# A change to a kernel

A Trainium2 kernel in Tile for eight cores. Each change is traced through the code before it is run; then its result is given, and at the end why.

## The inputs

From the reference program:

~~~python
kernel_name = 'mk_recurrent_d1_jaxref_r2_12dc44'
~~~

The reference program's inputs, by name, type and shape, before any split over the cores:

~~~text
L0_attn_x: bfloat16 [4, 1024, 1024]
L0_attn_qkv_w: bfloat16 [3072, 1024]
L0_attn_qkv_norm_w: bfloat16 [1024]
L0_attn_proj_w: bfloat16 [1024, 1024]
L0_attn_proj_norm_w: bfloat16 [1024]
L0_attn_norm_w: bfloat16 [1024]
L0_attn_s: bfloat16 [16]
L0_ffn_weight: bfloat16 [1024, 1024]
L0_ffn_bias: bfloat16 [1024]
~~~

## The kernel

This version passes the check below.

~~~python
import concourse.bass as bass
from concourse import mybir
from concourse.libnrt import (
    PhysicalAddress,
    get_dma_mask_from_physical,
    logical_to_physical_core_id,
)
from concourse.kernels.custom_comms.operand import DstId, remote_transfer
from concourse.masks import make_identity
F32 = mybir.dt.float32
BF = mybir.dt.bfloat16
U16 = mybir.dt.uint16
ALU = mybir.AluOpType
AF = mybir.ActivationFunctionType
AX = mybir.AxisListType
ET = mybir.EngineType
EPS32 = 1.1920928955078125e-07
NSTEP = 8
def input_shard_spec():
    hg = ("core_b", "hbm")
    return {
        "L0_attn_x": ("core_a", None, None),
        "L0_attn_proj_w": (hg, None),
        "L0_attn_norm_w": (hg,),
        "L0_attn_proj_norm_w": (hg,),
        "L0_attn_s": (hg,),
        "L0_ffn_weight": (hg, None),
        "L0_ffn_bias": (hg,),
    }
def _peers(arm):
    first = arm.logical - arm.logical % 8
    phys = [
        logical_to_physical_core_id(first + r, arm.node_id_4, trn_type="TRN2")
        for r in range(8)
    ]
    return arm.logical % 8, phys
def _split(me, dsts, total):
    per, taken, out = total // len(dsts), 0, {}
    for d in sorted(dsts, key=lambda d: bin(get_dma_mask_from_physical(me, d)).count("1")):
        free = get_dma_mask_from_physical(me, d) & ~taken
        mine = [e for e in range(16) if free >> e & 1][:per]
        assert len(mine) == per
        out[d] = sum(1 << e for e in mine)
        taken |= out[d]
    return [out[d] for d in dsts]
def kernel(tc, ins, outs):
    with tc.manual_schedule():
        _body(tc, ins, outs)
def _body(tc, ins, outs):
    nc = tc.nc
    x = ins["L0_attn_x"]
    qkv_w = ins["L0_attn_qkv_w"]
    proj_w = ins["L0_attn_proj_w"]
    ffn_w = ins["L0_ffn_weight"]
    out = outs[0]
    V, S, G, T = nc.vector, nc.scalar, nc.gpsimd, nc.tensor
    pools = []
    def pool(**kw):
        p = tc.tile_pool(**kw)
        pools.append(p)
        return p.__enter__()
    const = pool(name="const", bufs=1)
    wpool = pool(name="wpool", bufs=1)
    xin = pool(name="xin", bufs=1)
    hpool = pool(name="hpool", bufs=2)
    small = pool(name="small", bufs=4)
    zpool = pool(name="zpool", bufs=4)
    wkeep = pool(name="wkeep", bufs=1)
    wtmp_cm = tc.tile_pool(name="wtmp", bufs=1)
    wtmp = wtmp_cm.__enter__()
    psM = pool(name="psM", bufs=4, space=bass.MemoryType.PSUM)
    psS = pool(name="psS", bufs=2, space=bass.MemoryType.PSUM)
    psO = pool(name="psO", bufs=1, space=bass.MemoryType.PSUM)
    def sb(shape, dt=F32, name=None):
        return const.tile(shape, dt, name=name)
    wh = [[wtmp.tile([128, 1024], BF, name="wh%d_%d" % (j, i)) for i in range(2)] for j in range(3)]
    wn = {j: wkeep.tile([128, 2, 1024], BF, name="wn%d" % j) for j in (3, 4)}
    ffn_v = ffn_w[:, :].rearrange("(a p) d -> p a d", p=128)
    nc.scalar.dma_start(out=wn[3][:, 0, :], in_=ffn_v[:, 0, :])
    s_row = sb([1, 4], BF, "s_row")
    nc.scalar.dma_start(out=s_row[:], in_=ins["L0_attn_s"][:].unsqueeze(0))
    vec = sb([12, 128], BF, "vec")
    bias_bc = sb([128, 256], BF, "bias_bc")
    pid = nc.sync.partition_id()
    hg, bg = pid % 4, pid // 4
    xt = {}
    def load_x(rnd, bb):
        t = xin.tile([128, 1024], BF, name="xt%d" % bb)
        nc.sync.dma_start(out=t[:], in_=x[bb, bass.ds(hg * 128 + rnd * 512, 128), :])
        xt[rnd, bb] = t
    row0, row1 = hg * 256 + bg * 128, hg * 256 - bg * 128 + 128
    def load_qkv(j, i):
        row = row1 + j * 1024 if i else row0 + j * 1024
        nc.sync.dma_start(out=wh[j][i][:], in_=qkv_w[bass.ds(row, 128), :])
    load_x(0, 0)
    nc.sync.dma_start(out=wn[3][:, 1, :], in_=ffn_v[:, 1, :])
    load_x(0, 1)
    for j in range(3):
        load_qkv(j, 0)
    nc.sync.dma_start(out=vec[0:8, :], in_=ins["L0_attn_qkv_norm_w"][:].rearrange("(k p) -> k p", p=128))
    nc.sync.dma_start(out=vec[8:10, :], in_=ins["L0_attn_norm_w"][:].rearrange("(k p) -> k p", p=128))
    nc.sync.dma_start(out=vec[10:12, :], in_=ins["L0_attn_proj_norm_w"][:].rearrange("(k p) -> k p", p=128))
    nc.sync.dma_start(out=bias_bc[:], in_=ins["L0_ffn_bias"][:].partition_broadcast(128))
    bg_v = nc.vector.partition_id() // 4
    bg_s = nc.scalar.partition_id() // 4
    ones = sb([128, 128], F32, "ones")
    V.memset(ones[:], 1.0)
    onesb = sb([128, 128], BF, "onesb")
    V.memset(onesb[:], 1.0)
    mhalf = sb([128, 4], F32, "mhalf")
    V.memset(mhalf[:], -0.5)
    ident = sb([128, 128], BF, "ident")
    make_identity(nc, ident[:])
    iota_t = sb([128, 128], F32, "iota_t")
    G.iota(iota_t[:], pattern=[[1, 128]], base=0, channel_multiplier=0, allow_small_or_imprecise_dtypes=True)
    diff = sb([128, 128], F32, "diff")
    G.iota(diff[:], pattern=[[1, 128]], base=0, channel_multiplier=-1, allow_small_or_imprecise_dtypes=True)
    rev = sb([128, 1], F32, "rev")
    G.iota(rev[:], pattern=[[1, 1]], base=128, channel_multiplier=-1, allow_small_or_imprecise_dtypes=True)
    V.tensor_scalar(out=diff[:], in0=diff[:], scalar1=0.0, scalar2=None, op0=ALU.max)
    QB, VP, SB = [], [], []
    for i in range(2):
        t = sb([128, 2, 2, 2, 128], BF, "QB%d" % i)
        G.memset(t[:], 0.0)
        QB.append(t)
        t = sb([128, 2, 4, 128], BF, "VP%d" % i)
        G.memset(t[:], 0.0)
        VP.append(t)
        t = sb([128, 2, 2, 128], BF, "SB%d" % i)
        G.memset(t[:], 0.0)
        SB.append(t)
    S32 = [sb([128, 2, 2, 64], F32, "S32_%d" % i) for i in range(2)]
    mall = [sb([1, 8, 2], F32, "mall%d" % i) for i in range(3)]
    hT = [[wpool.tile([128, 1028], BF, name="hT%d_%d" % (c, bb)) for bb in range(2)] for c in range(NSTEP)]
    LAST = NSTEP - 1
    yall = [sb([128, 4, 520], BF, "yall%d" % c) for c in range(LAST)]
    yl = [sb([128, 4, 264], BF, "yl%d" % bb) for bb in range(2)]
    dpool = pool(name="dpool", bufs=1, space=bass.MemoryType.DRAM)
    obuf = [dpool.tile([4, 128, 1024], BF, name="obuf%d" % c) for c in range(LAST)]
    ol = [sb([128, 8, 256], BF, "ol%d" % bb) for bb in range(2)]
    groups = [list(range(8))]
    nsem = [3, 4, NSTEP + 1, NSTEP + 1, 7]
    col = tc.collective(
        replica_groups=groups, sems=sum(nsem),
        shared_outs=[t[:] for t in mall] + [t[:] for h in hT for t in h] + [t[:] for t in yall + yl + obuf + ol])
    cc = col.__enter__()
    free_sems = list(cc.sems)
    def take(n):
        r = free_sems[:n]
        del free_sems[:n]
        return r
    sem_m = take(3)
    sem_h = [take(2) for rnd in range(2)]
    sem_y = take(NSTEP + 1)
    sem_o = take(NSTEP + 1)
    slots = {"m": take(1), "h": take(2), "y": take(2), "o": take(2)}
    unsettled = {}
    def slot_of(key):
        (kind, i) = key
        ring = slots[kind]
        for k in [k for k in unsettled if k[0] == kind and (k[1] - i) % len(ring) == 0]:
            settle(k)
        return ring[i % len(ring)]
    def sent(key, slot, n, src):
        unsettled[key] = (slot, n, src)
    def settle(key):
        if key in unsettled:
            slot, n, src = unsettled.pop(key)
            cc.wait_inc(slot, n, acquire_for_writing=[src], block_collective=True)
    def mean_send(i, src):
        slot = slot_of(("m", i))
        for arm in tc.SwitchCoreId([ET.Pool], n=256):
            r, phys = _peers(arm)
            tr = []
            for d, m in zip(phys, _split(phys[r], phys, 16)):
                pa = PhysicalAddress.from_phys(d)
                tr.append(remote_transfer(dst_ids=[DstId(rid=pa.rid, pnc=pa.pnc)], dma_engine_mask=m,
                                          remote_sem=sem_m[i].sem, src=src, dst=mall[i][:, r, :]))
            cc.remote_dma_fused(tr, local_sem=slot)
        sent(("m", i), slot, 16, src)
        cc.wait_inc(sem_m[i], 16, acquire=[mall[i][:]])
    def group_send(key, src, dst_of, sem):
        slot = slot_of(key)
        for arm in tc.SwitchCoreId([ET.Pool], n=256):
            r, phys = _peers(arm)
            me, g0 = phys[r], r - r % 4
            dsts = phys[g0:g0 + 4]
            tr = []
            for d, m in zip(dsts, _split(me, dsts, 16)):
                pa = PhysicalAddress.from_phys(d)
                tr.append(remote_transfer(dst_ids=[DstId(rid=pa.rid, pnc=pa.pnc)], dma_engine_mask=m,
                                          remote_sem=sem.sem, src=src, dst=dst_of(r % 4)))
            cc.remote_dma_fused(tr, local_sem=slot)
        sent(key, slot, 16, src)
    def ln_stats(rnd, bb):
        st = small.tile([128, 2, 6], F32, name="st")
        for i in range(2):
            V.bn_stats(out=st[:, i, :], in_=xt[rnd, bb][:, i * 512:(i + 1) * 512])
        mv = small.tile([128, 2], F32, name="mv")
        V.bn_aggr(out=mv[:], in_=st[:])
        return (mv, *ln_tail(mv[:, 1:2], 1.0))
    def ln_tail(var, scale):
        a = small.tile([128, 2], F32, name="xa")
        V.tensor_scalar(out=a[:, 0:1], in0=var, scalar1=(1.0 + EPS32) * scale, scalar2=EPS32 * 1e-5, op0=ALU.mult, op1=ALU.add)
        V.tensor_scalar(out=a[:, 1:2], in0=var, scalar1=scale, scalar2=1e-5, op0=ALU.mult, op1=ALU.add)
        ap = small.tile([128, 2], F32, name="xap")
        G.tensor_tensor(out=ap[:], in0=a[:], in1=mhalf[:, 0:2], op=ALU.pow)
        return a, ap
    def ln_sum_act(rnd, bb):
        xv = xt[rnd, bb]
        mv = small.tile([128, 2], F32, name="mv")
        sums = small.tile([128, 2], F32, name="xsum")
        junk = new_z()
        jv = junk[:, 0:4, :].rearrange("p k f -> p (k f)")
        S.activation(out=jv, in_=xv[:], func=AF.Copy, accum_out=sums[:, 0:1])
        V.tensor_scalar(out=mv[:, 0:1], in0=sums[:, 0:1], scalar1=1.0 / 1024, scalar2=None, op0=ALU.mult)
        V.tensor_scalar(out=mv[:, 1:2], in0=sums[:, 0:1], scalar1=-1.0 / 1024, scalar2=None, op0=ALU.mult)
        S.activation(out=jv, in_=xv[:], func=AF.Square, bias=mv[:, 1:2], accum_out=sums[:, 1:2])
        return mv, sums
    def ln_ratio(stats, hs, part):
        mv, a, ap = stats
        if part == 0:
            ic = small.tile([128, 2], F32, name="xic")
            V.tensor_scalar(out=ic[:, 0:1], in0=ap[:, 1:2], scalar1=a[:, 0:1], scalar2=ap[:, 0:1], op0=ALU.mult, op1=ALU.mult)
            V.memset(hs[:, 1026:1028], 0.0)
            st_ic[0] = ic
        else:
            ic = st_ic[0]
            V.tensor_copy(out=hs[:, 1024:1025], in_=ic[:, 0:1])
            V.tensor_tensor(out=hs[:, 1025:1026], in0=ic[:, 0:1], in1=hs[:, 1024:1025], op=ALU.subtract)
    st_ic = {}
    def ln_apply(rnd, bb, stats, late=False):
        mv, a, ap = stats
        h = hpool.tile([128, 1024], BF, name="h")
        V.tensor_scalar(out=h[:], in0=xt[rnd, bb][:], scalar1=mv[:, 0:1], scalar2=ap[:, 0:1],
                        op0=ALU.subtract, op1=ALU.mult)
        hs = hpool.tile([128, 1028], BF, name="hsend")
        if not late:
            ln_ratio(stats, hs, 0)
            ln_ratio(stats, hs, 1)
        return h, hs
    def h_transpose(h):
        ps = psM.tile([128, 8, 128], BF, name="psT", tag="mm")
        for k in range(8):
            T.transpose(ps[:, k, :], h[:, k * 128:(k + 1) * 128], ident[:])
        return ps
    def send_h(rnd, bb, hs):
        group_send(("h", 2 * rnd + bb), hs[:], lambda g: hT[g + 4 * rnd][bb][:], sem_h[rnd][bb])
        cc.wait_inc(sem_h[rnd][bb], 16, acquire=[hT[g + 4 * rnd][bb][:] for g in range(4)])
    wq = wpool.tile([128, 8, 256], BF, name="wq")
    wkv = wpool.tile([128, 8, 512], BF, name="wkv")
    wf = wpool.tile([128, 8, 256], BF, name="wf")
    wp = wpool.tile([128, 8, 256], BF, name="wp")
    wT = [wq[:], wkv[:, :, 0:256], wkv[:, :, 256:512], wf[:], wp[:]]
    wabs = {}
    def w_and(j):
        t = wkeep.tile([128, 1024], BF, name="wabs", bufs=3)
        src = wh[j][0][:] if j < 3 else wn[j][:, bass.ds(bg_v, 1), :].rearrange("p a d -> p (a d)")
        V.tensor_scalar(out=t[:].bitcast(U16), in0=src.bitcast(U16), scalar1=0x7FFF, scalar2=None, op0=ALU.bitwise_and)
        wabs[j] = t
    def w_sum(j, dst):
        for i in range(8):
            T.matmul(dst, lhsT=wabs[j][:, i * 128:(i + 1) * 128], rhs=onesb[:, 0:1], start=i == 0, stop=i == 7)
    def w_tr(j, a):
        ps = psM.tile([128, 8, 128], BF, name="psT", tag="mm")
        for k in range(8):
            src = wh[j][a] if j < 3 else wn[j][:, a, :]
            T.transpose(ps[:, k, :], src[:, k * 128:(k + 1) * 128], ident[:])
        return ps
    def w_ev(j, a, ps, eng):
        dst = wT[j][:, :, a * 128:(a + 1) * 128]
        if eng is S:
            S.copy(out=dst, in_=ps[:])
        else:
            V.tensor_copy(out=dst, in_=ps[:])
    def z_act(z, w, inv):
        S.activation(out=z, in_=w, func=AF.Copy, scale=inv, bias=192.0)
    def z_dve(z, w, inv):
        V.tensor_scalar(out=z, in0=w, scalar1=inv, scalar2=192.0, op0=ALU.mult, op1=ALU.add)
    def z_low(z):
        V.tensor_scalar(out=z, in0=z, scalar1=-192.0, scalar2=-1.0, op0=ALU.add, op1=ALU.max)
    def z_high(w, z):
        V.tensor_scalar(out=w, in0=z, scalar1=1.0, scalar2=None, op0=ALU.min)
    def z_high_nw(w, z, nw):
        for k in range(8):
            V.tensor_scalar(out=w[:, k, :], in0=z[:, k, :], scalar1=1.0, scalar2=nw[:, k:k + 1], op0=ALU.min, op1=ALU.mult)
    def new_z():
        return zpool.tile([128, 8, 256], BF, name="z")
    def mean_in(i, lo):
        T.matmul(pacc[:, lo:lo + 16], lhsT=ones[0:1, :], rhs=mall[i][:].rearrange("p r f -> p (r f)"), start=True, stop=True)
        tot = sb([128, 2], F32, "tot%d" % i)
        V.tensor_reduce(out=tot[:], in_=pacc[:, lo:lo + 16].rearrange("p (r f) -> p f r", f=2), axis=AX.X, op=ALU.add)
        return tot
    st = {}
    def warm(n):
        for i in range(n):
            T.matmul(cps[:, 1, :, :].rearrange("p b t -> p (b t)"), lhsT=onesb[:], rhs=wf[:, 0, :], start=True, stop=True)
    def htv(c, bb, k):
        return hT[c][bb][:, k * 128:(k + 1) * 128]
    def new_mm():
        return psM.tile([128, 2, 256], F32, name="mm", tag="mm")
    def qk_mm(c, j, ps, bb):
        for p in range(2):
            for k in range(8):
                T.matmul(ps[:, p, bb * 128:(bb + 1) * 128], lhsT=wT[j][:, k, p * 128:(p + 1) * 128],
                         rhs=htv(c, bb, k), start=k == 0, stop=k == 7)
    def q_ev(c, ps):
        qb = QB[c % 2]
        pv = ps[:].rearrange("q p (b t) -> q (p b) t", b=2)
        qv = qb[:].rearrange("q p b h t -> q (p b) h t")
        V.tensor_copy(out=qv[0:64, :, 0, :], in_=pv[0:64])
        S.copy(out=qv[64:128, :, 1, :], in_=pv[64:128])
        ql = work.tile([128, 2, 2, 128], BF, name="ql")
        V.tensor_tensor(out=ql[:], in0=ps[:].rearrange("q p (b t) -> q p b t", b=2),
                        in1=lamq[:].unsqueeze(2).to_broadcast([128, 2, 2, 128]), op=ALU.mult)
        st["ql", c] = ql
    def k_ev(c, ps):
        kt = work.tile([128, 2, 256], BF, name="kt")
        S.copy(out=kt[:], in_=ps[:])
        st["kt", c] = kt
    def tok_mm(c, j, ps, bb):
        for k in range(8):
            T.matmul(ps[:, bb, :], lhsT=htv(c, bb, k), rhs=wT[j][:, k, :], start=k == 0, stop=k == 7)
    def v_ev(c, ps):
        vp = VP[c % 2]
        vv = bass.AP(vp.tensor, vp[:].offset, [vp[:].ap[0], [256, 4], [192, 2], [1, 64]])
        S.copy(out=vv, in_=ps[:].rearrange("q b (p h e) -> q (b p) h e", p=2, h=2))
    def scores(c):
        last = c == NSTEP - 1
        qb, kt = QB[c % 2], st["kt", c]
        sps = []
        for bb in range(2):
            ps = psS.tile([128, 4, 128], F32, name="sc")
            for p in range(2):
                T.matmul(ps[:, 2 * p:2 * p + 2, :], lhsT=kt[:, p, bb * 128:(bb + 1) * 128],
                         rhs=qb[:, p, bb, :, :], start=True, stop=True)
            sps.append(ps)
        if not last:
            kps = psM.tile([128, 8, 128], BF, name="psT", tag="mm")
            for bb in range(2):
                for p in range(2):
                    T.transpose(kps[:, bb * 2 + p, :], kt[:, p, bb * 128:(bb + 1) * 128], ident[:])
        st["pr"] = []
        for bb in range(2):
            pm = work.tile([128, 4, 128], BF, name="pm", bufs=3)
            V.tensor_tensor(out=pm[:], in0=sps[bb][:], in1=mask[:], op=ALU.mult)
            st["pr"].append(pm)
        if not last:
            kr = work.tile([128, 2, 4, 64], BF, name="kr")
            V.tensor_tensor(out=kr[:], in0=kps[:, 0:4, :].rearrange("q (b p) (h d) -> q b (p h) d", b=2, h=2),
                            in1=lamr[:].unsqueeze(1).unsqueeze(3).to_broadcast([128, 2, 4, 64]), op=ALU.mult)
            st["kr"] = kr
    def ops_mm(c):
        pr, vp, ql, sbd = st["pr"], VP[c % 2], st["ql", c], SB[(c + 1) % 2]
        if c < LAST:
            ops = st["ops"] = psO.tile([128, 2, 2, 128], F32, name="ops")
            dst = [[ops[:, p, bb, :] for p in range(2)] for bb in range(2)]
        else:
            for bb in range(2):
                st["ops", bb] = psO.tile([128, 2, 128], F32, name=("ops", "kvps")[bb])
            dst = [[st["ops", bb][:, p, :] for p in range(2)] for bb in range(2)]
        for bb in range(2):
            for p in range(2):
                for h in range(2):
                    T.matmul(dst[bb][p], lhsT=vp[:, bb, 2 * p + h, :], rhs=pr[bb][:, 2 * p + h, :],
                             start=h == 0, stop=(h == 1 and c == 0))
                if c > 0:
                    T.matmul(dst[bb][p], lhsT=sbd[:, bb, p, :], rhs=ql[:, p, bb, :], start=False, stop=True)
    def kv_mm(c):
        vp, kr = VP[c % 2], st["kr"]
        kvp = psO.tile([128, 2, 2, 128], F32, name="kvps")
        for bb in range(2):
            for p in range(2):
                rhs = bass.AP(vp.tensor, vp[:].offset + bb * 512 + p * 256, [vp[:].ap[0], [192, 2], [1, 64]])
                T.matmul(kvp[:, bb, p, :], lhsT=kr[:, bb, 2 * p:2 * p + 2, :].rearrange("q h d -> q (h d)"),
                         rhs=rhs, start=True, stop=True)
        st["kvp"] = kvp
    def y_scale(c):
        ops = st["ops"]
        ysend = work.tile([128, 520], BF, name="ysend", bufs=4)
        sq = work.tile([128, 2, 2, 128], BF, name="sq")
        S.activation(out=sq[:], in_=ops[:], func=AF.Square)
        for p in range(2):
            V.tensor_scalar(out=ysend[:, p * 256:(p + 1) * 256], in0=ops[:, p, :, :].rearrange("q b t -> q (b t)"),
                            scalar1=nwy[:, p:p + 1], scalar2=None, op0=ALU.mult)
        st["ysend"], st["sq"] = ysend, sq
    def y_scale_last(bb):
        ops = st["ops", bb]
        ysend = work.tile([128, 264], BF, name="ysl", bufs=2)
        sq = work.tile([128, 2, 128], BF, name="sql", bufs=2)
        S.activation(out=sq[:], in_=ops[:], func=AF.Square)
        for p in range(2):
            V.tensor_scalar(out=ysend[:, p * 128:(p + 1) * 128], in0=ops[:, p, :],
                            scalar1=nwy[:, p:p + 1], scalar2=None, op0=ALU.mult)
        return ysend, sq
    def stats_last(bb, ysend, sq):
        sps = psS.tile([128, 2], F32, name="sc")
        for p in range(2):
            T.matmul(sps[:], lhsT=sq[:, p, :], rhs=stw[:, p, :], start=p == 0, stop=p == 1)
        V.tensor_copy(out=ysend[:, 256:258], in_=sps[:])
        V.tensor_tensor(out=ysend[:, 258:260], in0=sps[:], in1=ysend[:, 256:258], op=ALU.subtract)
        V.memset(ysend[:, 260:264], 0.0)
        i = LAST + bb
        group_send(("y", i), ysend[:], lambda g: yl[bb][:, g, :], sem_y[i])
        cc.wait_inc(sem_y[i], 16, acquire=[yl[bb][:]])
    def kv_add(c):
        s_new, kvp = S32[c % 2], st["kvp"]
        for hh in range(2):
            sl = slice(64 * hh, 64 * hh + 64)
            kvs = kvp[sl, :, :, 64 * hh:64 * hh + 64]
            if c == 0:
                V.tensor_copy(out=s_new[sl], in_=kvs)
            else:
                V.tensor_tensor(out=s_new[sl], in0=kvs, in1=st["dec"][sl], op=ALU.add)
    def kv_post(c):
        s_new, sb_new = S32[c % 2], SB[c % 2]
        for hh in range(2):
            sl = slice(64 * hh, 64 * hh + 64)
            G.tensor_copy(out=sb_new[sl, :, :, 64 * hh:64 * hh + 64], in_=s_new[sl])
        dec = small.tile([128, 2, 2, 64], F32, name="dec", bufs=2)
        G.tensor_tensor(out=dec[:], in0=s_new[:], in1=lamT[:].unsqueeze(1).unsqueeze(3).to_broadcast([128, 2, 2, 64]),
                        op=ALU.mult)
        st["dec"] = dec
    def stats_mm(c):
        sq = st["sq"]
        sps = psS.tile([128, 2, 2], F32, name="sc")
        for bb in range(2):
            for p in range(2):
                T.matmul(sps[:, bb, :], lhsT=sq[:, p, bb, :], rhs=stw[:, p, :], start=p == 0, stop=p == 1)
        spf = sps[:].rearrange("q b s -> q (b s)")
        ysend = st["ysend"]
        V.tensor_copy(out=ysend[:, 512:516], in_=spf)
        V.tensor_tensor(out=ysend[:, 516:520], in0=spf, in1=ysend[:, 512:516], op=ALU.subtract)
    def send_y(c):
        group_send(("y", c), st["ysend"][:], lambda g: yall[c][:, g, :], sem_y[c])
        cc.wait_inc(sem_y[c], 16, acquire=[yall[c][:]])
    gs = {}
    fs_of = {}
    def ffn_fs(c, eng):
        fs = small.tile([128, 2], F32, name="fs", bufs=6)
        for bb in range(2):
            eng.tensor_tensor(out=fs[:, bb:bb + 1], in0=hT[c][bb][:, 1024:1025], in1=hT[c][bb][:, 1025:1026], op=ALU.add)
        eng.tensor_tensor(out=fs[:], in0=fs[:], in1=meff[:, 1:2].to_broadcast([128, 2]), op=ALU.mult)
        return fs
    def ffn_ev(c, ps):
        fs = fs_of.pop(c) if c in fs_of else ffn_fs(c, V)
        zf = work.tile([128, 2, 256], F32, name="zf")
        for bb in range(2):
            V.scalar_tensor_tensor(out=zf[:, bb, :], in0=ps[:, bb, :], scalar=fs[:, bb:bb + 1], in1=bias_bc[:],
                                   op0=ALU.mult, op1=ALU.add)
        g = work.tile([128, 2, 256], BF, name="g", bufs=6)
        S.activation(out=g[:], in_=zf[:], func=AF.Silu)
        gs[c] = g
    def rr_chain(c, ya, lo, nb, scaled=True):
        ss = small.tile([128, 2 * nb], F32, name="ss%d" % nb)
        V.tensor_reduce(out=ss[:], in_=ya[:, :, lo:lo + 4 * nb].rearrange("q g (l f) -> q f g l", l=2), axis=AX.XY, op=ALU.add)
        sv_ = ss[:].rearrange("q (b s) -> q b s", s=2)
        r1 = small.tile([128, nb], F32, name="r1%d" % nb)
        V.tensor_scalar(out=r1[:], in0=sv_[:, :, 0], scalar1=cst[:, 2:3], scalar2=1e-6 * EPS32, op0=ALU.mult, op1=ALU.add)
        r2 = small.tile([128, nb], F32, name="r2%d" % nb)
        V.scalar_tensor_tensor(out=r2[:], in0=sv_[:, :, 1], scalar=cst[:, 0:1], in1=r1[:], op0=ALU.mult, op1=ALU.add)
        G.tensor_tensor(out=r2[:], in0=r2[:], in1=mhalf[:, 0:nb], op=ALU.pow)
        if not scaled:
            return r2
        rr = small.tile([128, nb], F32, name="rr%d" % nb)
        G.tensor_tensor(out=rr[:], in0=r2[:], in1=cst[:, 1:2].to_broadcast([128, nb]), op=ALU.mult)
        return rr
    def proj_mm(c, bb, ps):
        ya = yall[c]
        for j in range(8):
            o = (j % 2) * 256 + bb * 128
            T.matmul(ps[:, bb, :], lhsT=ya[:, j // 2, o:o + 128], rhs=wT[4][:, j, :], start=j == 0, stop=j == 7)
    def proj_ev(c, ps, rr):
        g = gs[c]
        tmp = work.tile([128, 2, 256], BF, name="tmp")
        for bb in range(2):
            V.scalar_tensor_tensor(out=tmp[:, bb, :], in0=ps[:, bb, :], scalar=rr[:, bb:bb + 1], in1=g[:, bb, :],
                                   op0=ALU.mult, op1=ALU.mult)
        ob = work.tile([128, 2, 256], BF, name="ob", bufs=4)
        V.tensor_tensor(out=ob[:], in0=tmp[:], in1=xs[:, :, c, :], op=ALU.add)
        return ob
    def send_o(c, ob):
        slot = slot_of(("o", c))
        for arm in tc.SwitchCoreId([ET.Pool, ET.SP], n=256):
            r, phys = _peers(arm)
            pa = PhysicalAddress.from_phys(phys[0])
            (m,) = _split(phys[r], [phys[0]], 8)
            g0 = (r % 4) * 256
            cc.remote_dma_fused([remote_transfer(
                dst_ids=[DstId(rid=pa.rid, pnc=pa.pnc)], dma_engine_mask=m, remote_sem=sem_o[c].sem, src=ob[:],
                dst=obuf[c][2 * (r // 4):2 * (r // 4) + 2, :, g0:g0 + 256].rearrange("b p f -> p b f"))], local_sem=slot)
            if r == 0:
                cc.wait_inc(sem_o[c], 64, acquire=[obuf[c][:]])
                nc.sync.dma_start(out=out[:, c * 128:(c + 1) * 128, :], in_=obuf[c][:])
        sent(("o", c), slot, 8, ob[:])
    def out_last(bb, gl):
        c = LAST
        rr = rr_chain(c, yl[bb], 256, 1, False)
        ps = new_mm()
        for j in range(8):
            o = (j % 2) * 128
            T.matmul(ps[:, 0, :], lhsT=yl[bb][:, j // 2, o:o + 128], rhs=wT[4][:, j, :], start=j == 0, stop=j == 7)
        tmp = work.tile([128, 256], BF, name="tmpl")
        V.scalar_tensor_tensor(out=tmp[:], in0=ps[:, 0, :], scalar=rr[:, 0:1], in1=gl[:, bb, :], op0=ALU.mult, op1=ALU.mult)
        ob = work.tile([128, 256], BF, name="obl")
        V.tensor_tensor(out=ob[:], in0=tmp[:], in1=xs[:, bb, c, :], op=ALU.add)
        i = LAST + bb
        slot = slot_of(("o", i))
        for arm in tc.SwitchCoreId([ET.Pool, ET.SP], n=256):
            r, phys = _peers(arm)
            pa = PhysicalAddress.from_phys(phys[0])
            (m,) = _split(phys[r], [phys[0]], 8)
            cc.remote_dma_fused([remote_transfer(
                dst_ids=[DstId(rid=pa.rid, pnc=pa.pnc)], dma_engine_mask=m, remote_sem=sem_o[i].sem, src=ob[:],
                dst=ol[bb][:, r, :])], local_sem=slot)
            if r == 0:
                cc.wait_inc(sem_o[i], 64, acquire=[ol[bb][:]])
                for bg in range(2):
                    nc.sync.dma_start(
                        out=out[2 * bg + bb, c * 128:(c + 1) * 128, :].rearrange("p (h f) -> p h f", h=4),
                        in_=ol[bb][:, 4 * bg:4 * bg + 4, :])
        sent(("o", i), slot, 8, ob[:])
    def proj_scale():
        tot = mean_in(2, 64)
        V.tensor_scalar(out=meff[:, 2:3], in0=tot[:, 0:1], scalar1=1.0 / (1024 * 1024), scalar2=1e-5, op0=ALU.mult, op1=ALU.max)
        V.reciprocal(out=minv[:, 2:3], in_=meff[:, 2:3])
    def proj_tr():
        zp = new_z()
        st["zp"] = zp
        for a in range(2):
            z_act(zp[:, :, a * 128:(a + 1) * 128], w_tr(4, a)[:], minv[:, 2:3])
    def proj_quant():
        zp = st["zp"]
        z_low(zp[:, :, 0:256])
        z_high(wp[:], zp[:, :, 0:256])
        m3 = sb([128, 1], F32, "m3")
        V.tensor_scalar(out=m3[:], in0=meff[:, 0:1], scalar1=meff[:, 0:1], scalar2=meff[:, 0:1], op0=ALU.mult, op1=ALU.mult)
        V.tensor_scalar(out=cst[:, 0:1], in0=m3[:], scalar1=m3[:, 0:1], scalar2=1.0 / (64 * 1024), op0=ALU.mult, op1=ALU.mult)
        V.tensor_scalar(out=cst[:, 1:2], in0=m3[:], scalar1=meff[:, 2:3], scalar2=0.125, op0=ALU.mult, op1=ALU.mult)
        V.tensor_scalar(out=cst[:, 2:3], in0=cst[:, 0:1], scalar1=EPS32, scalar2=None, op0=ALU.mult)
    cps = psO.tile([128, 2, 2, 128], F32, name="ops")
    T.matmul(cps[:, 0, 0, 0:4], lhsT=onesb[0:1, :], rhs=s_row[:], start=True, stop=True)
    s_neg = sb([128, 4], F32, "s_neg")
    V.tensor_scalar(out=s_neg[:], in0=cps[:, 0, 0, 0:4], scalar1=-1.0, scalar2=None, op0=ALU.mult)
    sc_neg = sb([128, 2], F32, "sc_neg")
    sv = s_neg[:].rearrange("p (a b) -> p a b", b=2)
    V.tensor_copy(out=sc_neg[0:64, :], in_=sv[0:64, :, 0])
    V.tensor_copy(out=sc_neg[64:128, :], in_=sv[64:128, :, 1])
    lamq = sb([128, 2, 128], BF, "lamq")
    lamT = sb([128, 2], F32, "lamT")
    mask = sb([128, 4, 128], F32, "mask")
    lamr = sb([128, 4], F32, "lamr")
    pacc = psO.tile([128, 512], F32, name="kvps")
    meff = sb([128, 3], F32, "meff")
    minv = sb([128, 3], F32, "minv")
    msend = [sb([1, 2], F32, "msend%d" % i) for i in range(3)]
    part = sb([128, 8], F32, "part")
    for t in msend:
        V.memset(t[:], 0.0)
    f0 = w_tr(3, 0)
    w_ev(3, 0, f0, S)
    stx = small.tile([128, 2, 6], F32, name="st")
    for i in range(2):
        V.bn_stats(out=stx[:, i, :], in_=xt[0, 0][:, i * 512:(i + 1) * 512])
    w_and(3)
    mvx = small.tile([128, 2], F32, name="mv")
    V.bn_aggr(out=mvx[:], in_=stx[:])
    st00 = (mvx, *ln_tail(mvx[:, 1:2], 1.0))
    f1 = w_tr(3, 1)
    w_ev(3, 1, f1, S)
    w_sum(3, pacc[:, 3:4])
    V.tensor_copy(out=part[:, 3:4], in_=pacc[:, 3:4])
    T.matmul(cps[0:1, 0, 1, 8:9], lhsT=part[:, 3:4], rhs=ones[:, 0:1], start=True, stop=True)
    V.tensor_copy(out=msend[1][:, 0:1], in_=cps[0:1, 0, 1, 8:9])
    mean_send(1, msend[1][:])
    h00, hs00 = ln_apply(0, 0, st00, late=True)
    qa = w_tr(0, 0)
    hp = h_transpose(h00)
    ln_ratio(st00, hs00, 0)
    w_and(0)
    mv1, sum1 = ln_sum_act(0, 1)
    w_and(1)
    ln_ratio(st00, hs00, 1)
    w_and(2)
    V.tensor_copy(out=hs00[:, 0:1024], in_=hp[:].rearrange("p k t -> p (k t)"))
    send_h(0, 0, hs00)
    w_sum(0, pacc[:, 0:1])
    w_sum(1, pacc[:, 1:2])
    w_sum(2, pacc[:, 2:3])
    V.tensor_copy(out=part[:, 0:3], in_=pacc[:, 0:3])
    T.matmul(cps[0:1, 0, 1, 0:3], lhsT=ones[:, 0:1], rhs=part[:, 0:3], start=True, stop=True)
    a1, ap1 = ln_tail(sum1[:, 1:2], 1.0 / 1024)
    V.tensor_reduce(out=msend[0][:, 0:1], in_=cps[0:1, 0, 1, 0:3], axis=AX.X, op=ALU.add)
    mean_send(0, msend[0][:])
    totF = mean_in(1, 32)
    V.tensor_scalar(out=meff[:, 1:2], in0=totF[:, 0:1], scalar1=1.0 / (1024 * 1024), scalar2=None, op0=ALU.mult)
    V.tensor_scalar(out=minv[:, 1:2], in0=meff[:, 1:2], scalar1=1e-10, scalar2=None, op0=ALU.add)
    V.reciprocal(out=minv[:, 1:2], in_=minv[:, 1:2])
    ka = w_tr(1, 0)
    va = w_tr(2, 0)
    h01, hs01 = ln_apply(0, 1, (mv1, a1, ap1), late=True)
    z = new_z()
    zf_ = z[:]
    z_dve(zf_, wf[:], minv[:, 1:2])
    ln_ratio((mv1, a1, ap1), hs01, 0)
    z_low(zf_)
    ln_ratio((mv1, a1, ap1), hs01, 1)
    z_high(wf[:], zf_)
    for h in range(4):
        S.activation(out=mask[:, h, :], in_=diff[:], func=AF.Exp, scale=s_neg[:, h:h + 1])
    warm(2)
    hp = h_transpose(h01)
    S.copy(out=hs01[:, 0:1024], in_=hp[:].rearrange("p k t -> p (k t)"))
    send_h(0, 1, hs01)
    for p in range(2):
        S.activation(out=lamq[:, p, :], in_=iota_t[:], func=AF.Exp, scale=sc_neg[:, p:p + 1])
    S.activation(out=lamT[:], in_=sc_neg[:], func=AF.Exp, scale=128.0)
    S.activation(out=lamr[:], in_=s_neg[:], func=AF.Exp, scale=rev[:, 0:1])
    G.affine_select(out=mask[:], in_=mask[:], pattern=[[0, 4], [1, 128]], compare_op=ALU.is_ge,
                    fill=0.0, base=0, channel_multiplier=-1)
    vps = psS.tile([128, 12], BF, name="sc")
    T.transpose(vps[:], vec[:], ident[0:12, 0:12])
    vcol = sb([128, 12], F32, "vcol")
    V.tensor_copy(out=vcol[:], in_=vps[:])
    nwq32, nwo32 = vcol[:, 0:8], vcol[:, 8:10]
    stw = sb([128, 2, 2], BF, "stw")
    G.memset(stw[:], 1.0)
    G.tensor_tensor(out=stw[:, :, 1], in0=nwo32, in1=nwo32, op=ALU.mult)
    nwy = sb([128, 2], F32, "nwy")
    G.tensor_tensor(out=nwy[:], in0=nwo32, in1=vcol[:, 10:12], op=ALU.mult)
    cst = sb([128, 4], F32, "cst")
    gate = sb([1, 4], BF, "gate")
    nc.sync.dma_start(out=gate[:, 0:2], in_=hs00[0:1, 0:2])
    load_qkv(0, 1)
    load_qkv(1, 1)
    load_qkv(2, 1)
    nc.sync.dma_start(out=gate[:, 2:4], in_=hs01[0:1, 0:2])
    nc.sync.dma_start(out=wn[4][:], in_=proj_w[:, :].rearrange("(a p) d -> p a d", p=128))
    load_x(1, 1)
    load_x(1, 0)
    xs = wpool.tile([128, 2, NSTEP, 256], BF, name="xs")
    for bb in range(2):
        nc.sync.dma_start(out=xs[:, bb, :, :],
                          in_=x[bb].rearrange("(c p) d -> p c d", p=128)[:, :, bass.ds(hg * 256, 256)])
    def z_of(z, j, i, ps, eng):
        bgr = bg_s if eng is S else bg_v
        lo = bgr * -128 + 128 if i else bgr * 128
        dst = z[:, :, bass.ds(lo, 128)]
        if eng is S:
            z_act(dst, ps[:], minv[:, 0:1])
        else:
            z_dve(dst, ps[:], minv[:, 0:1])
    psf = {}
    warm(2)
    totA = mean_in(0, 16)
    V.tensor_scalar(out=meff[:, 0:1], in0=totA[:, 0:1], scalar1=1.0 / (3072 * 1024), scalar2=1e-5, op0=ALU.mult, op1=ALU.max)
    V.reciprocal(out=minv[:, 0:1], in_=meff[:, 0:1])
    zq, zk, zv = new_z(), new_z(), new_z()
    z_of(zq, 0, 0, qa, S)
    warm(2)
    z_of(zk, 1, 0, ka, S)
    qb = w_tr(0, 1)
    z_of(zq, 0, 1, qb, S)
    z_low(zq[:])
    z_high_nw(wq[:], zq[:], nwq32)
    psf[0] = psS.tile([128, 2, 256], F32, name="sc")
    tok_mm(0, 3, psf[0], 0)
    z_of(zv, 2, 0, va, S)
    kb = w_tr(1, 1)
    z_of(zk, 1, 1, kb, S)
    psf[1] = psS.tile([128, 2, 256], F32, name="sc")
    tok_mm(1, 3, psf[1], 0)
    vb = w_tr(2, 1)
    z_of(zv, 2, 1, vb, S)
    w_and(4)
    z_low(zk[:])
    z_high_nw(wT[1], zk[:], nwq32)
    psf[2] = new_mm()
    tok_mm(2, 3, psf[2], 0)
    psf[3] = new_mm()
    tok_mm(3, 3, psf[3], 0)
    early = 4
    for c in range(early):
        fs_of[c] = ffn_fs(c, G)
    tok_mm(0, 3, psf[0], 1)
    w_sum(4, pacc[:, 4:5])
    V.tensor_copy(out=part[:, 4:5], in_=pacc[:, 4:5])
    tok_mm(1, 3, psf[1], 1)
    T.matmul(cps[0:1, 0, 1, 9:10], lhsT=part[:, 4:5], rhs=ones[:, 0:1], start=True, stop=True)
    V.tensor_copy(out=msend[2][:, 0:1], in_=cps[0:1, 0, 1, 9:10])
    mean_send(2, msend[2][:])
    z_low(zv[:])
    z_high_nw(wT[2], zv[:], nwq32)
    tok_mm(2, 3, psf[2], 1)
    tok_mm(3, 3, psf[3], 1)
    stx = {}
    for bb in (1, 0):
        mvx, smx = ln_sum_act(1, bb)
        stx[bb] = (mvx, *ln_tail(smx[:, 1:2], 1.0 / 1024))
    wtmp_cm.__exit__(None, None, None)
    work = pool(name="work", bufs=2, reuse_waits="tile")
    psq = new_mm()
    qk_mm(0, 0, psq, 0)
    qk_mm(0, 0, psq, 1)
    ffn_ev(0, psf[0])
    q_ev(0, psq)
    ffn_ev(1, psf[1])
    for c in range(NSTEP):
        last = c == LAST
        psk = new_mm()
        qk_mm(c, 1, psk, 0)
        qk_mm(c, 1, psk, 1)
        k_ev(c, psk)
        if last:
            rr = rr_chain(c - 1, yall[c - 1], 512, 2)
            psp = new_mm()
            proj_mm(c - 1, 0, psp)
            proj_mm(c - 1, 1, psp)
        psv = new_mm()
        tok_mm(c, 2, psv, 0)
        tok_mm(c, 2, psv, 1)
        v_ev(c, psv)
        if c == 0:
            ffn_ev(2, psf[2])
            ffn_ev(3, psf[3])
            proj_scale()
        if last:
            send_o(c - 1, proj_ev(c - 1, psp, rr))
        scores(c)
        if c == 0:
            proj_tr()
            psq = new_mm()
            qk_mm(1, 0, psq, 0)
        elif c < early:
            psq = new_mm()
            qk_mm(c + 1, 0, psq, 0)
            qk_mm(c + 1, 0, psq, 1)
            rr = rr_chain(c - 1, yall[c - 1], 512, 2)
        elif last:
            psf[c] = new_mm()
            tok_mm(c, 3, psf[c], 0)
        else:
            psf[c] = new_mm()
            tok_mm(c, 3, psf[c], 0)
            tok_mm(c, 3, psf[c], 1)
            ffn_ev(c, psf[c])
            rr = rr_chain(c - 1, yall[c - 1], 512, 2)
        ops_mm(c)
        if last:
            yy = [y_scale_last(bb) for bb in range(2)]
            for bb in range(2):
                stats_last(bb, *yy[bb])
            tok_mm(c, 3, psf[c], 1)
            ffn_ev(c, psf[c])
            gl = work.tile([128, 2, 256], BF, name="gl", bufs=1)
            V.tensor_scalar(out=gl[:], in0=gs[c][:], scalar1=cst[:, 1:2], scalar2=None, op0=ALU.mult)
            out_last(0, gl)
            out_last(1, gl)
            break
        kv_mm(c)
        y_scale(c)
        kv_add(c)
        if c == 0:
            qk_mm(1, 0, psq, 1)
        elif c < early:
            psp = new_mm()
            proj_mm(c - 1, 0, psp)
        else:
            psq = new_mm()
            qk_mm(c + 1, 0, psq, 0)
        stats_mm(c)
        send_y(c)
        if c >= early:
            qk_mm(c + 1, 0, psq, 1)
        q_ev(c + 1, psq)
        if 0 < c < early:
            proj_mm(c - 1, 1, psp)
        if c < 2:
            h, hs = ln_apply(1, 1 - c, stx[1 - c])
            hp = h_transpose(h)
            S.copy(out=hs[:, 0:1024], in_=hp[:].rearrange("p k t -> p (k t)"))
        if c >= early:
            psp = new_mm()
            proj_mm(c - 1, 0, psp)
            proj_mm(c - 1, 1, psp)
        kv_post(c)
        if c > 0:
            ob = proj_ev(c - 1, psp, rr)
        if c < 2:
            send_h(1, 1 - c, hs)
        if c > 0:
            send_o(c - 1, ob)
        if c == 0:
            proj_quant()
    for key in list(unsettled):
        settle(key)
    col.__exit__(None, None, None)
    for p in reversed(pools):
        p.__exit__(None, None, None)
~~~

## The check

Each version is built for the chip and then run in the instruction-level simulator with its race detector on. The run must end, and the outputs must be finite and agree with the reference within bounds. A version can fail by a data race, a semaphore race, a deadlock, NaN or inf, wrong values, a read of memory that it has not written, or a refusal by the build. The simulator fills memory that was never written with NaN and refuses most reads of bytes that still belong to an earlier tile. Tile gives a tile its slot at its first write; tiles of one tag take their slots in the order in which the code first writes them, while other ready work may be reordered; a deadlock over slots is found when the kernel is built. The race detector takes semaphore waits and drains, with what follows from them, as order. Queue order serves between TensorE's matmuls and transposes, except in the row-tile case below; on another engine it does not order a compute instruction's write after an earlier compute instruction's read, whatever the distance. It also counts as data races, when nothing orders them, two engines on one PSUM bank and 32-partition quadrant, reads included; two matmuls from different row tiles of one tiling mode into one bank and quadrant; and two Pool instructions in which different Q7 cores both read or both write the same 16 partitions, the cores being counted from each operand's start partition. A wait on an engine's compute instruction covers its earlier compute instructions. Most reads of SBUF or PSUM bytes last written under another tensor's name are refused, padding included.

## Change 1, to the kernel above

~~~diff
--- before.py
+++ after.py
@@ -199,24 +199,24 @@
         mv = small.tile([128, 2], F32, name="mv")
         V.bn_aggr(out=mv[:], in_=st[:])
         return (mv, *ln_tail(mv[:, 1:2], 1.0))
-    def ln_tail(var, scale):
+    def ln_tail(var, scale, eng=V):
         a = small.tile([128, 2], F32, name="xa")
-        V.tensor_scalar(out=a[:, 0:1], in0=var, scalar1=(1.0 + EPS32) * scale, scalar2=EPS32 * 1e-5, op0=ALU.mult, op1=ALU.add)
-        V.tensor_scalar(out=a[:, 1:2], in0=var, scalar1=scale, scalar2=1e-5, op0=ALU.mult, op1=ALU.add)
+        eng.tensor_scalar(out=a[:, 0:1], in0=var, scalar1=(1.0 + EPS32) * scale, scalar2=EPS32 * 1e-5, op0=ALU.mult, op1=ALU.add)
+        eng.tensor_scalar(out=a[:, 1:2], in0=var, scalar1=scale, scalar2=1e-5, op0=ALU.mult, op1=ALU.add)
         ap = small.tile([128, 2], F32, name="xap")
         G.tensor_tensor(out=ap[:], in0=a[:], in1=mhalf[:, 0:2], op=ALU.pow)
         return a, ap
-    def ln_sum_act(rnd, bb):
+    def ln_sum_act(rnd, bb, eng):
         xv = xt[rnd, bb]
         mv = small.tile([128, 2], F32, name="mv")
         sums = small.tile([128, 2], F32, name="xsum")
-        junk = new_z()
-        jv = junk[:, 0:4, :].rearrange("p k f -> p (k f)")
+        jv = new_z()[:, 0:4, :].rearrange("p k f -> p (k f)")
         S.activation(out=jv, in_=xv[:], func=AF.Copy, accum_out=sums[:, 0:1])
-        V.tensor_scalar(out=mv[:, 0:1], in0=sums[:, 0:1], scalar1=1.0 / 1024, scalar2=None, op0=ALU.mult)
-        V.tensor_scalar(out=mv[:, 1:2], in0=sums[:, 0:1], scalar1=-1.0 / 1024, scalar2=None, op0=ALU.mult)
-        S.activation(out=jv, in_=xv[:], func=AF.Square, bias=mv[:, 1:2], accum_out=sums[:, 1:2])
-        return mv, sums
+        eng.tensor_scalar(out=mv[:, 0:1], in0=sums[:, 0:1], scalar1=1.0 / 1024, scalar2=None, op0=ALU.mult)
+        eng.tensor_scalar(out=mv[:, 1:2], in0=sums[:, 0:1], scalar1=-1.0 / 1024, scalar2=None, op0=ALU.mult)
+        return mv, sums, jv
+    def ln_sq_act(rnd, bb, mv, sums, jv):
+        S.activation(out=jv, in_=xt[rnd, bb][:], func=AF.Square, bias=mv[:, 1:2], accum_out=sums[:, 1:2])
     def ln_ratio(stats, hs, part):
         mv, a, ap = stats
         if part == 0:
@@ -294,7 +294,7 @@
     st = {}
     def warm(n):
         for i in range(n):
-            T.matmul(cps[:, 1, :, :].rearrange("p b t -> p (b t)"), lhsT=onesb[:], rhs=wf[:, 0, :], start=True, stop=True)
+            T.matmul(cps[:, 1, :, :].rearrange("p b t -> p (b t)"), lhsT=onesb[:], rhs=wn[3][:, 0, 0:256], start=True, stop=True)
     def htv(c, bb, k):
         return hT[c][bb][:, k * 128:(k + 1) * 128]
     def new_mm():
@@ -578,7 +578,8 @@
     hp = h_transpose(h00)
     ln_ratio(st00, hs00, 0)
     w_and(0)
-    mv1, sum1 = ln_sum_act(0, 1)
+    mv1, sum1, jv = ln_sum_act(0, 1, V)
+    ln_sq_act(0, 1, mv1, sum1, jv)
     w_and(1)
     ln_ratio(st00, hs00, 1)
     w_and(2)
@@ -674,17 +675,17 @@
     z_of(zv, 2, 1, vb, S)
     w_and(4)
     z_low(zk[:])
-    z_high_nw(wT[1], zk[:], nwq32)
     psf[2] = new_mm()
     tok_mm(2, 3, psf[2], 0)
     psf[3] = new_mm()
     tok_mm(3, 3, psf[3], 0)
+    w_sum(4, pacc[:, 4:5])
+    V.tensor_copy(out=part[:, 4:5], in_=pacc[:, 4:5])
+    z_high_nw(wT[1], zk[:], nwq32)
     early = 4
     for c in range(early):
         fs_of[c] = ffn_fs(c, G)
     tok_mm(0, 3, psf[0], 1)
-    w_sum(4, pacc[:, 4:5])
-    V.tensor_copy(out=part[:, 4:5], in_=pacc[:, 4:5])
     tok_mm(1, 3, psf[1], 1)
     T.matmul(cps[0:1, 0, 1, 9:10], lhsT=part[:, 4:5], rhs=ones[:, 0:1], start=True, stop=True)
     V.tensor_copy(out=msend[2][:, 0:1], in_=cps[0:1, 0, 1, 9:10])
@@ -694,9 +695,10 @@
     tok_mm(2, 3, psf[2], 1)
     tok_mm(3, 3, psf[3], 1)
     stx = {}
+    sums = {bb: ln_sum_act(1, bb, G) for bb in (1, 0)}
     for bb in (1, 0):
-        mvx, smx = ln_sum_act(1, bb)
-        stx[bb] = (mvx, *ln_tail(smx[:, 1:2], 1.0 / 1024))
+        ln_sq_act(1, bb, *sums[bb])
+        stx[bb] = (sums[bb][0], *ln_tail(sums[bb][1][:, 1:2], 1.0 / 1024, G))
     wtmp_cm.__exit__(None, None, None)
     work = pool(name="work", bufs=2, reuse_waits="tile")
     psq = new_mm()
@@ -745,6 +747,8 @@
             tok_mm(c, 3, psf[c], 1)
             ffn_ev(c, psf[c])
             rr = rr_chain(c - 1, yall[c - 1], 512, 2)
+        if c < 2:
+            h, hs = ln_apply(1, 1 - c, stx[1 - c])
         ops_mm(c)
         if last:
             yy = [y_scale_last(bb) for bb in range(2)]
@@ -776,7 +780,6 @@
         if 0 < c < early:
             proj_mm(c - 1, 1, psp)
         if c < 2:
-            h, hs = ln_apply(1, 1 - c, stx[1 - c])
             hp = h_transpose(h)
             S.copy(out=hs[:, 0:1024], in_=hp[:].rearrange("p k t -> p (k t)"))
         if c >= early:
~~~

### Trace

1. The hunks in order.
- `ln_tail` gains `eng=V`; the two writes of `a` (tag `xa`) go to that engine.
- `ln_sum_act` gains `eng`, writes `mv` there, and returns `jv`; its Square moves to `ln_sq_act`. Tags `mv`, `xsum`, `z`.
- `warm` streams `wn[3][:, 0, 0:256]` instead of `wf[:, 0, :]`, into `cps` (tag `ops`).
- The (0,1) call becomes two calls, on V.
- `w_sum(4)` and the copy to `part[:, 4:5]` move up, and `z_high_nw(wT[1], ...)` moves behind them. Bank `pacc`.
- The round-1 statistics issue both Copies first, with `mv` and `a` computed on G.
- `ln_apply(1, 1 - c, ...)` for c = 0, 1 moves from after `send_y`/`q_ev` to before `ops_mm(c)`. Tags `h`, `hsend` (hpool, bufs=2), `xic`.

2. Are the new G operands legal? `sums`, `mv` and `a` are SBUF tiles of 128 partitions starting at 0, and the scalars are immediates. No PSUM is touched. `sums[:, 0:1]` is written by the Copy's `accum_out` and `sums[:, 1:2]` by the Square's, each before its reader. The pow then reads `a` on G; every operand starts at partition 0, so each Q7 core reads the partitions it wrote itself. Tile places the semaphores. Closed by the shapes.

3. Do the `z` slots hold? First writes run: jv(0,1) #1, z for wf #2, zq #3, zk #4, zv #5, jv(1,1) #6, jv(1,0) #7, zp #8, over four slots. #6 follows #2, whose last reader is `z_high(wf[:], zf_)`. #7 follows zq, last read in `z_high_nw(wq[:], zq[:], nwq32)`. Both readers come well earlier on V. #6 and #7 being live together adds nothing, since zk and zv hold the other two slots. `zp` follows zk, whose last reader `z_high_nw(wT[1], ...)` still precedes the loop. The temporary inside `jv = new_z()[...]` resembles `w_tr(4, a)[:]`, and the access pattern keeps naming the tensor.

4. Is `wn[3][:, 0, 0:256]` written before `warm`? `nc.scalar.dma_start(out=wn[3][:, 0, :], ...)` is the first load, and `w_tr(3, 0)` reads it before any warm. `wkeep` stays open to the end. The moving operand is 256 contiguous bf16, legal for a matmul. The warm write shares the `cps` bank with V's read for `msend[0]`; Tile's same-bank tracking within a tensor orders the two. Clearing the bank's bits harms nothing, because every `cps` group is a single matmul. Closed.

5. Can moving `w_sum(4)` block? V now waits at the `part[:, 4:5]` copy for PE to pass `tok_mm(2, ...)` and `tok_mm(3, ...)`. Those need hT(·,0) and two `mm` slots. The `mm` tiles are f0, f1, qa, hp, ka, va, hp, qb, kb, vb, psf2, psf3; psf2 reuses the second hp and psf3 reuses qb, both evacuated on S before this point. None of that needs `wT[1]`. `wabs[4]` comes from `w_and(4)`, earlier on V. The eight accumulating matmuls remain consecutive in `pacc`, and `qk_mm(0, 1)` reads `wT[1]` later. Closed.

6. Does S waiting for G's `mv` close a loop? G reaches it behind `mean_send(2)`, which needs V and PE work already placed before it, and the peers' same send. No peer's `mean_send(2)` needs this core's round-1 statistics. Closed.

7. The move of `ln_apply`: who frees its slots? The `hsend` tiles are hs00 #1, hs01 #2, the c = 0 tile #3 and the c = 1 tile #4, over two slots. #3 therefore takes hs00's bytes. Its first write is `V.memset(hs[:, 1026:1028], 0.0)`, in `ln_ratio(stats, hs, 0)`.

8. When is hs00 finished with? Its remote send has the key ("h", 0), recorded by `unsettled[key] = (slot, n, src)`. The wait is `cc.wait_inc(slot, n, acquire_for_writing=[src], block_collective=True)`. The `h` ring has two entries, so ("h", 1) does not settle ("h", 0): (0 − 1) % 2 = 1. Key ("h", 2), from `send_h(1, 1, hs)` at c = 0, does: (0 − 2) % 2 = 0. No earlier line settles it. The gate DMA only reads hs00. Receiving sem_h[0][0] shows that hs00 reached this core, not that the copies to its three peers have been read out. The memset of #3 must therefore follow the settle inside `send_h(1, 1, hs)`.

9. Where does that settle sit relative to V? Sends run in Pool arms (`tc.SwitchCoreId([ET.Pool], n=256)`), and the settle blocks the collective side. In the text at c = 0, before `send_h(1, 1, hs)`, stand `send_y(0)` and `kv_post(0)`. `send_y(0)` reads `ysend`, written on V in `y_scale(0)` and `stats_mm(0)`. `kv_post(0)` on G reads `s_new`, written on V in `kv_add(0)`.

10. Before the change, V ran `y_scale(0)`, `kv_add(0)`, `stats_mm(0)` and `q_ev(1)`, then `ln_apply`. Pool could pass `send_y(0)` and `kv_post(0)`, reach the settle, and free hs00 while V stood at the memset. That order has no loop.

11. After the change, V reaches `ln_apply(1, 1, ...)` ahead of `ops_mm(0)`. Its write of `h` goes through, since h00 was read by `h_transpose` long ago, and so does the write of `ic`. V then stands at the memset of #3 until hs00 is released. The release needs Pool's settle; Pool must first do `send_y(0)`, which needs V's `ysend`; that write stands behind the memset on V. `kv_post(0)` closes a second loop through `kv_add(0)`.

12. Could V step over the memset? The body runs under `with tc.manual_schedule():`, which points to each engine following the written order, though its code is not printed. If V's later work could be moved ahead, the loop would open. c = 1 has the same pattern: tile #4 over hs01, settled at `send_h(1, 0)` behind `send_y(1)`.

13. Could the memset go without the settle? Then the base would have let V overwrite hs00 with its remote send unawaited. The passing base therefore likely has the dependency of step 8.

14. Weighing: the engine, `warm` and `w_sum` edits all close. The hoisted `ln_apply` makes V wait for a slot freed by a Pool wait that stands behind a send needing V's later output. This depends on order alone, so it should show as a slot deadlock at the build. The remaining doubt is whether manual scheduling may move V's later work past the blocked write. The forecast is a deadlock.

Verdict before the run: it deadlocks (chance of passing: 14 in 100).

### Result

The version deadlocked.

~~~text
concourse.bass_interp.DeadlockException: Deadlock detected!
Tile hsend_2116 (needed by I-2119, InstMemset from kernel.py::225) is waiting for a slot of tag 'hsend' (without tag= or offset=, a tile's tag is its name) of pool 'hpool' (bufs=2); all of that tag's slots are held by hsend_1175, hsend_562.
If the tiles on a line above must be live at the same time, raise bufs= for their tag or give some of them another tag.
Core 0, ins I-2120, InstTensorCopy from kernel.py::229 deadlocked waiting for instruction I-2119, InstMemset from kernel.py::225 to start in instruction I-2120
Core 0, ins I-2121, InstTensorTensor from kernel.py::230 deadlocked waiting for instruction I-2120, InstTensorCopy from kernel.py::229 to complete in instruction I-2121
Core 0, ins I-2139, InstTensorScalarPtr from kernel.py::384 deadlocked waiting for instruction I-2121, InstTensorTensor from kernel.py::230 to start in instruction I-2139
Core 0, ins I-2140, InstTensorScalarPtr from kernel.py::384 deadlocked waiting for instruction I-2139, InstTensorScalarPtr from kernel.py::384 to start in instruction I-2140
Core 0, ins I-2141, InstTensorCopy from kernel.py::412 deadlocked waiting for instruction I-2140, InstTensorScalarPtr from kernel.py::384 to start in instruction I-2141
Core 0, ins I-2142, InstTensorCopy from kernel.py::412 deadlocked waiting for instruction I-2141, InstTensorCopy from kernel.py::412 to start in instruction I-2142
Core 0, ins I-2164, InstTensorCopy from kernel.py::432 deadlocked waiting for instruction I-2142, InstTensorCopy from kernel.py::412 to start in instruction I-2164
Core 0, ins I-2165, InstTensorTensor from kernel.py::433 deadlocked waiting for instruction I-2164, InstTensorCopy from kernel.py::432 to complete in instruction I-2165
Core 0, ins I-2166, BassTileSwitchBlock from kernel.py::184 deadlocked waiting for instruction I-2139, InstTensorScalarPtr from kernel.py::384 to complete in instruction I-2166
Core 0, ins I-2166, BassTileSwitchBlock from kernels/til
~~~

## Trying a fix

Step 11 found it: memset I-2119 wants hsend_2116's slot, held by hsend_562 and hsend_1175. `y_scale` I-2139 waits through I-2120 and I-2121; switch block I-2166 waits for I-2139. The message is cut there. Only the `h` write may stay hoisted; both iterations' `hs` writes must return behind `send_y`.

~~~diff
--- before.py
+++ after.py
@@ -749,5 +749,5 @@
             rr = rr_chain(c - 1, yall[c - 1], 512, 2)
         if c < 2:
-            h, hs = ln_apply(1, 1 - c, stx[1 - c])
+            h, hs = ln_apply(1, 1 - c, stx[1 - c], late=True)
         ops_mm(c)
         if last:
@@ -781,4 +781,6 @@
             proj_mm(c - 1, 1, psp)
         if c < 2:
+            ln_ratio(stx[1 - c], hs, 0)
+            ln_ratio(stx[1 - c], hs, 1)
             hp = h_transpose(h)
             S.copy(out=hs[:, 0:1024], in_=hp[:].rearrange("p k t -> p (k t)"))
~~~

With `late=True` the hoisted call writes only `h`, whose slot's last reader is an early `h_transpose`. The first `hs` write returns behind `y_scale`, `kv_add`, `stats_mm` and `q_ev`, so Pool can reach the settle, at c = 0 and c = 1 alike. No tile is added. V still waits early for G's `ap`, which needs only earlier work. A fault hidden in the round-1 statistics or the moved `w_sum(4)` remains possible, but a pass is likely. Chance of passing: 86 in 100.

The patched version passed the check.

The run confirms that the deferred `hs` writes end the deadlock at c = 0 and c = 1; the patched version was not run on a chip, and no run tested the other hunks alone. The patch cures the fault and gives up the hoist of the `ln_ratio` writes. "Only the `h` write may stay hoisted" is false: `ic` takes no `hsend` slot. "must return behind `send_y`" is too strict: behind `stats_mm` is enough.

## Why change 1 failed

In this kernel a sent tile keeps its slot until the blocking Pool wait for its send, which names the tile in `acquire_for_writing`. `send_h(1, 1, hs)` has key ("h", 2·1+1) = ("h", 3). Since (1 − 3) % 2 = 0 and (0 − 3) % 2 = 1, it settles ("h", 1) and frees hs01. Before the change, V's writes for `send_y(0)` and `kv_post(0)` preceded `ln_apply`. After it, the memset of the third `hsend` tile stands ahead of them on V: it waits for hs01's slot, the Pool wait that frees the slot stands behind `send_y(0)` and `kv_post(0)`, and both of these wait for V. The message shows the held slots, V's chain and a switch block of `group_send` waiting for `y_scale`. That the freeing wait stands behind that send on Pool is read from the code, since the message is cut.

On a chip. The build stops while the instructions are being ordered, so no program exists and nothing reaches a chip.

The trace in hindsight. The forecast was right. Step 11 decided it, with the right loop but the wrong tile. Step 8 names the wrong key: "Key ("h", 2), from `send_h(1, 1, hs)`" is ("h", 3); it settles ("h", 1), so the third tile waits for hs01's slot, and step 7's "#3 therefore takes hs00's bytes" is false too. Steps 10 and 11 carry the slip: "free hs00" and "until hs00 is released" should name hs01. Step 12's "tile #4 over hs01, settled at `send_h(1, 0)`" is hs00: that send's key ("h", 2) settles ("h", 0). Step 12 also rested on the unprinted `manual_schedule`; the message settles it, since V's later writes wait behind the memset. Step 13 inferred the release rule from the passing kernel. Step 6 wrongly counts "the peers' same send" among what G waits for: a `cc.wait_inc` without `block_collective=True` holds no engine by itself, and the accesses of `mall[2]` that wait for it come later; the closing of step 6 stands. Step 5's pairs, "psf2 reuses the second hp and psf3 reuses qb", follow a strict rotation, which this code cannot have: the second `hp` would then wait for `qa`, and S reads `qa` only after it has copied the second `hp`. The closing of step 5 needs only that the earlier `mm` tiles are read, on S or earlier on V, without `wT[1]`, and it stands. The patched version passing with the other hunks unchanged supports the closings of steps 2 to 6.

To carry over. When a tile's first write moves ahead of other work on its engine, compute which key the slot ring settles and check that the Pool wait freeing a slot does not stand behind a send or other Pool work needing that engine's later output.
